# Layer 1 moved to two-chunk groups, with per-trip rings for the Vector engine's scalar operands and fewer waits in its edge loop

A Trainium2 kernel in raw Bass, reviewed for correctness before it was run.

## The reference

~~~python
import numpy as np
import jax
import jax.numpy as jnp
def _softmax(x, axis=-1):
    return jax.nn.softmax(x, axis=axis)
def _gelu(x):
    return jax.nn.gelu(x, approximate=True)
def _silu(x):
    return jax.nn.silu(x)
def _sigmoid(x):
    return jax.nn.sigmoid(x)
def _layernorm(x, axis=-1, eps=1e-05):
    m = jnp.mean(x, axis=axis, keepdims=True)
    v = jnp.var(x, axis=axis, keepdims=True)
    return (x - m) / jnp.sqrt(v + eps)
def _scatter_add(tgt, idx, src, axis=0):
    return tgt.at[idx].add(src)
def _segment_sum(src, seg, n):
    return jax.ops.segment_sum(src, seg, n)
kernel_name = 'mk_gnn_resnorm_d2_gnn_r8_466ef2'
def setup_inputs(seed: int=0):
    np.random.seed(seed)
    _w = jnp.asarray
    def _rec_inputs():
        import jax
        import jax.numpy as jnp
        _gk = jax.random.key(seed)
        x = -0.0002117 + 1 * jax.random.normal(jax.random.fold_in(_gk, 1), (6250, 512), jnp.float32)
        _s = jax.random.randint(jax.random.fold_in(_gk, 2), (50000,), 0, 6250, jnp.int32)
        _d = jax.random.randint(jax.random.fold_in(_gk, 3), (50000,), 0, 6250, jnp.int32)
        _loop = jnp.arange(6250, dtype=jnp.int32)
        src = jnp.concatenate([_s, _d, _loop])
        dst = jnp.concatenate([_d, _s, _loop])
        _o = jnp.argsort(dst, stable=True)
        src = src[_o]
        dst = dst[_o]
        return (x, src, dst)
    x, src, dst = _rec_inputs()
    def _L0_gnn_setup():
        import jax, jax.numpy as jnp
        import numpy as np
        N_NODES = 6250
        key = jax.random.key(seed)
        ks = jax.random.split(key, 5)
        d_in, d_out = (512, 512)
        n_edges = 100000
        x = jax.random.normal(ks[0], (N_NODES, d_in), dtype=jnp.float32)
        edge_index = jax.random.randint(ks[1], (2, n_edges), 0, N_NODES, dtype=jnp.int64)
        s = 1.0 / np.sqrt(d_in)
        W_l = jax.random.uniform(ks[2], (d_out, d_in), dtype=jnp.float32, minval=-s, maxval=s)
        b_l = jax.random.uniform(ks[3], (d_out,), dtype=jnp.float32, minval=-s, maxval=s)
        W_r = jax.random.uniform(ks[4], (d_out, d_in), dtype=jnp.float32, minval=-s, maxval=s)
        return {'x': x, 'edge_index': edge_index, 'W_l': W_l, 'b_l': b_l, 'W_r': W_r}
    _L0_gnn_all = _L0_gnn_setup()
    _L0_gnn_in = {k: v for k, v in _L0_gnn_all.items() if k in ('W_l', 'b_l', 'W_r')}
    del _L0_gnn_all
    def _L1_gnn_setup():
        import jax, jax.numpy as jnp
        import numpy as np
        N_NODES = 1250
        N_EDGES = 20000
        DIM = 512
        LN_EPS = 1e-05
        key = jax.random.key(seed)
        ks = jax.random.split(key, 6)
        scale = 1.0 / np.sqrt(DIM)
        h = jax.random.normal(ks[0], (N_NODES, DIM), dtype=jnp.float32)
        edge_index = jax.random.randint(ks[1], (2, N_EDGES), 0, N_NODES, dtype=jnp.int32)
        W_self = jax.random.normal(ks[2], (DIM, DIM), dtype=jnp.float32) * scale
        b_self = jnp.zeros((DIM,), dtype=jnp.float32)
        W_neigh = jax.random.normal(ks[3], (DIM, DIM), dtype=jnp.float32) * scale
        b_neigh = jnp.zeros((DIM,), dtype=jnp.float32)
        ln_gamma = jnp.ones((DIM,), dtype=jnp.float32)
        ln_beta = jnp.zeros((DIM,), dtype=jnp.float32)
        return {'h': h, 'edge_index': edge_index, 'W_self': W_self, 'b_self': b_self, 'W_neigh': W_neigh, 'b_neigh': b_neigh, 'ln_gamma': ln_gamma, 'ln_beta': ln_beta}
    _L1_gnn_all = _L1_gnn_setup()
    _L1_gnn_in = {k: v for k, v in _L1_gnn_all.items() if k in ('W_self', 'b_self', 'W_neigh', 'b_neigh', 'ln_gamma', 'ln_beta')}
    del _L1_gnn_all
    return {'x': x, 'src': src, 'dst': dst, 'L0_gnn_W_l': _L0_gnn_in['W_l'], 'L0_gnn_b_l': _L0_gnn_in['b_l'], 'L0_gnn_W_r': _L0_gnn_in['W_r'], 'L1_gnn_W_self': _L1_gnn_in['W_self'], 'L1_gnn_b_self': _L1_gnn_in['b_self'], 'L1_gnn_W_neigh': _L1_gnn_in['W_neigh'], 'L1_gnn_b_neigh': _L1_gnn_in['b_neigh'], 'L1_gnn_ln_gamma': _L1_gnn_in['ln_gamma'], 'L1_gnn_ln_beta': _L1_gnn_in['ln_beta']}
def reference(x, src, dst, L0_gnn_W_l, L0_gnn_b_l, L0_gnn_W_r, L1_gnn_W_self, L1_gnn_b_self, L1_gnn_W_neigh, L1_gnn_b_neigh, L1_gnn_ln_gamma, L1_gnn_ln_beta):
    import jax
    import jax.numpy as jnp
    def _L0_gnn_ref(x, edge_index, W_l, b_l, W_r):
        import jax, jax.numpy as jnp
        import numpy as np
        N_NODES = 6250
        x_l = x @ W_l.T + b_l
        src, dst = (edge_index[0], edge_index[1])
        agg = jax.ops.segment_sum(x_l[src], dst, num_segments=N_NODES)
        deg = jax.ops.segment_sum(jnp.ones_like(src, dtype=x.dtype), dst, num_segments=N_NODES)
        out_l = agg / jnp.maximum(deg, 1.0)[:, None]
        out_r = x @ W_r.T
        return out_l + out_r
    def _L1_gnn_ref(h, edge_index, W_self, b_self, W_neigh, b_neigh, ln_gamma, ln_beta):
        import jax, jax.numpy as jnp
        import numpy as np
        N_NODES = 1250
        N_EDGES = 20000
        DIM = 512
        LN_EPS = 1e-05
        n = h.shape[0]
        src = edge_index[0]
        dst = edge_index[1]
        msg = h[dst] @ W_neigh.T + b_neigh
        neigh = jax.ops.segment_sum(msg, src, num_segments=n)
        deg = jax.ops.segment_sum(jnp.ones(src.shape, h.dtype), src, num_segments=n)
        deg = jnp.maximum(deg, 1.0)
        neigh = neigh / deg[:, None]
        out = jax.nn.relu(h @ W_self.T + b_self + neigh)
        x = h + out
        mean = jnp.mean(x, axis=-1, keepdims=True)
        var = jnp.mean(jnp.square(x - mean), axis=-1, keepdims=True)
        return (x - mean) * jax.lax.rsqrt(var + LN_EPS) * ln_gamma + ln_beta
    edge_index = jnp.stack([src, dst])
    x = _layernorm(x + _L0_gnn_ref(x, edge_index, L0_gnn_W_l, L0_gnn_b_l, L0_gnn_W_r), axis=-1)
    x = _layernorm(x + _L1_gnn_ref(x, edge_index, L1_gnn_W_self, L1_gnn_b_self, L1_gnn_W_neigh, L1_gnn_b_neigh, L1_gnn_ln_gamma, L1_gnn_ln_beta), axis=-1)
    return x
_drawn_inputs = setup_inputs
def setup_inputs(seed=0):
    import zlib
    import numpy as np
    out = dict(_drawn_inputs(seed))
    spreads = {'L1_gnn_b_self': (0.0, 0.268),
     'L1_gnn_b_neigh': (0.0, 0.27),
     'L1_gnn_ln_gamma': (1.0, 0.2),
     'L1_gnn_ln_beta': (0.0, 0.1)}
    factors = {}
    for name, (base, spread) in spreads.items():
        noise = np.random.default_rng([zlib.crc32(name.encode()), seed]).standard_normal(out[name].shape)
        drawn = base * np.exp(spread * noise) if base else spread * noise
        out[name] = jnp.asarray(drawn.astype(out[name].dtype))
    for name, factor in factors.items():
        out[name] = (out[name] * factor).astype(out[name].dtype)
    return out
~~~

## The kernel before

This version passed the check below.

Parts that the change does not touch are left out, as marked.

~~~python
import concourse.bass as bass
from concourse import mybir
from contextlib import ExitStack
P = 128
def gnn_two_layers(nc, x, src, dst, w_l_t, b_l, w_r_t, w_self_t, b_self, w_neigh_t, b_neigh, gamma, beta, out):
    f32, f16, bf16, i32 = mybir.dt.float32, mybir.dt.float16, mybir.dt.bfloat16, mybir.dt.int32
    ALU, ACT, AX = mybir.AluOpType, mybir.ActivationFunctionType, mybir.AxisListType
    ds = bass.ds
    N, D = x.shape
    E = src.shape[0]
    T = -(-N // P)
    LAST = N - (T - 1) * P
    KC = D // P
    U = 16
    H = U // 2
    EC = -(-(-(-E // P)) // U) * U
    EFULL, EREST = E // EC, E - E // EC * EC
    GROUP = (2, 1)
    GROUPS = [-(-(-(-E // (P * g)) + T - 1) * g // U) * U // g for g in GROUP]
    assert -(-E // P) + T <= GROUPS[1]
    CHUNKS = [n * g for n, g in zip(GROUPS, GROUP)]
    WIN = P * GROUP[0]
    NWIN = -(-E // WIN)
    WB = 4
    WP = NWIN // WB
    WREST = E - (NWIN - 1) * WIN
    assert WB * WP == NWIN and GROUPS[0] <= 512 and NWIN + T - 1 <= GROUPS[0]
    CW = max(CHUNKS)
    EPS = 1e-5
    GB = 8
    SB = 8
    PB = 4
    TW = 2 * D + 4
    XS = 14
    HS = 10
    assert D ** 0.5 * 2 ** HS < 65504
    BATCH = 7
    NOWHERE = 8191
    assert NOWHERE // P >= T
    assert T % BATCH == 0 and BATCH <= GB
    ctx = ExitStack()
    with ctx:
        def sb(name, shape, dt):
            return ctx.enter_context(nc.sbuf_tensor(name, shape, dt))
        def sem(name):
            return ctx.enter_context(nc.semaphore(name))
        tri = sb("tri", [P, P], f32)
        ones = sb("ones", [P, P], f32)
        ident = sb("ident", [P, P], f32)
        iota_node = sb("iota_node", [P, P], f16)
        iota_chunk = sb("iota_chunk", [P, CW], f16)
        iota_bin = sb("iota_bin", [P, T], f32)
        eps = sb("eps", [P, 1], f32)
        zeros = sb("zeros", [P, D + 1], f32)
        edges = sb("edges", [P, 2, EC], i32)
        flat = sb("flat", [P, 6 * EC], f32)
        inta, intb = (flat[:, k * EC:(k + 1) * EC].bitcast(i32) for k in (0, 1))
        val1, val2, run, pos = (flat[:, k * EC:(k + 1) * EC] for k in (2, 3, 4, 5))
        hi, lo = run, pos
        W4 = "p (b j) -> p b j"
        win_i = [flat[0:WP, k * WB * WIN:(k + 1) * WB * WIN].rearrange(W4, b=WB).bitcast(i32) for k in (0, 1)]
        win_f = [flat[0:WP, k * WB * WIN:(k + 1) * WB * WIN].rearrange(W4, b=WB) for k in (2, 3)]
        win_t = flat[0:WP, 4 * WB * WIN:4 * WB * WIN + WB * P].rearrange(W4, b=WB)
        binf = sb("binf", [P, EC], f16)
        mask = sb("mask", [P, EC], f16)
        totals = sb("totals", [P, T], f32)
        nch = sb("nch", [P, T], f32)
        nchi = sb("nchi", [P, T], i32)
        cend = sb("cend", [P, T], f32)
        cstart = sb("cstart", [P, T], f32)
        base = sb("base", [P, T], f32)
        cs_col = sb("cs_col", [T, 1], f32)
        past_bins = sb("past_bins", [T, 1], f32)
        w_ti = sb("w_ti", [WP, 2, WB], i32)
        w_tf = sb("w_tf", [WP, 2, WB], f32)
        w_n = sb("w_n", [WP, WB], f32)
        w_0 = sb("w_0", [WP, WB], f32)
        w_1 = sb("w_1", [WP, WB], f32)
        w_d = sb("w_d", [WP, WB], f32)
        bad = sb("bad", [P, 1], f32)
        unsorted = sb("unsorted", [1, 1], i32)
        spot = sb("spot", [P, PB, P], f16)
        put1 = sb("put1", [P, PB, P], f16)
        put2 = sb("put2", [P, PB, P], f16)
        where = sb("where", [P, PB, CW], f16)
        w_hot = where[0:WP, :, :].bitcast(f32).rearrange("p a c -> p (a c)")[:, 0:WB * GROUPS[0]].rearrange(
            "p (b c) -> p b c", b=WB)
        past = where[0:T, :, :].bitcast(f32).rearrange("p a c -> p (a c)")[:, 0:CW]
        g_idx = [sb(f"g_idx{l}", [P, CHUNKS[l]], i32) for l in range(2)]
        g_loc = [sb(f"g_loc{l}", [P, CHUNKS[l]], f32) for l in range(2)]
        g_tile = [sb(f"g_tile{l}", [1, CHUNKS[0]], i32) for l in range(2)]
        dst_next = g_idx[1][:, 0:EC]
        idx_ring = sb("idx_ring", [P, U], i32)
        rows = sb("rows", [P, GB, TW], f16)
        onehot = sb("onehot", [P, SB, P], bf16)
        acc = sb("acc", [P, T, D + 1], f32)
        rdeg = sb("rdeg", [P, T], f32)
        has = sb("has", [P, T], f32)
        top = sb("top", [P, T], f32)
        scale = sb("scale", [P, T], f32)
        inv = sb("inv", [P, T], f32)
        w_a = sb("w_a", [P, KC, D], f32)
        w_b = sb("w_b", [P, KC, D], f32)
        vec = [where[:, :, :].bitcast(f32).rearrange("p a c -> p (a c)")[:, k * D:(k + 1) * D] for k in range(3)]
        vec += [edges[:, :, :].bitcast(f32).rearrange("p a c -> p (a c)")[:, k * D:(k + 1) * D] for k in range(2)]
        OB = 4
        plain = rows[:, :, :].rearrange("p b w -> p (b w)")
        own = plain[:, 0:2 * OB * D].bitcast(f32).rearrange("p (b d) -> p b d", b=OB)
        res = plain[:, 2 * OB * D:2 * (OB + 2) * D].bitcast(f32).rearrange("p (b d) -> p b d", b=2)
        assert 2 * (OB + 2) * D <= 6 * TW
        res_tab = rows[:, 6:8, :]
        mean_nb = flat[:, 0:2 * D].rearrange("p (b d) -> p b d", b=2)
        t_nb = flat[:, 2 * D:4 * D].rearrange("p (b d) -> p b d", b=2)
        t_own = flat[:, 4 * D:6 * D].rearrange("p (b d) -> p b d", b=2)
        r, y = flat[:, 6 * D:7 * D], flat[:, 7 * D:8 * D]
        st = sb("st", [P, 6], f32)
        mv = sb("mv", [P, 2], f32)
        sd = sb("sd", [P, 1], f32)
        rs = sb("rs", [P, 1], f32)
        ps = ctx.enter_context(nc.psum_tensor("ps", [P, 8, 512], f32))
        tables = [nc.dram_tensor(f"table{l}", [T * P, TW], f16, kind="Internal").ap() for l in range(2)]
        h_dram = nc.dram_tensor("h_scratch", [T * P, D], f32, kind="Internal").ap()
        s_pad = sem("s_pad")
        s_edges = sem("s_edges")
        s_wins = sem("s_wins")
        s_vec = sem("s_vec")
        s_x = [sem(f"s_x{k}") for k in range(5)]
        s_iota = sem("s_iota")
        s_sel = sem("s_sel")
        s_const = sem("s_const")
        s_w = sem("s_w")
        v = sem("v")
        s_scale = sem("s_scale")
        s_high = sem("s_high")
        s_low = sem("s_low")
        s_tail = sem("s_tail")
        s_tab = [sem(f"s_tab{k}") for k in range(BATCH)]
        s_zero = sem("s_zero")
        s_wn = sem("s_wn")
        s_w0 = sem("s_w0")
        s_whot = sem("s_whot")
        s_win = sem("s_win")
        s_flag = sem("s_flag")
        v_gen = sem("v_gen")
        lists = {0: {}, 1: {}}
        for l in range(2):
            for name in ("tot", "cnt", "cs", "cscol", "cscp", "past", "tile", "spot", "where", "put", "placed", "list"):
                lists[l][name] = sem(f"s_{name}{l}")
        s_idx = sem("s_idx")
        s_row = [sem(f"s_row{k}") for k in range(GB)]
        s_hot = sem("s_hot")
        s_mm = sem("s_mm")
        s_acc = sem("s_acc")
        s_deg = sem("s_deg")
        s_own = [sem(f"s_own{k}") for k in range(OB)]
        s_mean = sem("s_mean")
        s_tr = sem("s_tr")
        s_tc = sem("s_tc")
        s_proj = sem("s_proj")
        s_var = sem("s_var")
        s_sd = sem("s_sd")
        s_hi = sem("s_hi")
        s_tails = sem("s_tails")
        s_res = sem("s_res")
        s_st = [sem(f"s_st{k}") for k in range(2)]
        block = ctx.enter_context(nc.Block())
        XG = 12
        def chunk0(layer):
            return layer * CHUNKS[0]
        def group0(layer):
            return layer * GROUPS[0]
        def slot_tiles(slots, k):
            return (T - 1 - k) // slots + 1
        def stored(layer, t, k):
            n = (t - k) // 2 + 1
            return 32 * n if layer == 0 else 32 * slot_tiles(2, k) + 16 * n
        def loaded(layer, t, k):
            return 16 * (layer * slot_tiles(OB, k) + (t - k) // OB + 1)
        def over_tiles(eng, body):
            for t in range(OB):
                body(t, t)
            with eng.Fori(1, T // OB - 1) as i:
                for k in range(OB):
                    body(OB * i + k, k)
            for t in range(T // OB * OB - OB, T):
                body(t, t % OB)
        def mod2(t, k):
            return k % 2
        @block.sync
        def _(sp):
            sp.wait_ge(s_pad, 3)
            for a, given in enumerate((src, dst)):
                sp.dma_start(edges[0:EFULL, a, :], given[0:EFULL * EC].rearrange("(p c) -> p c", c=EC)).then_inc(s_edges, 16)
                sp.dma_start(edges[EFULL:EFULL + 1, a, 0:EREST],
                             given[EFULL * EC:E].rearrange("(p c) -> p c", p=1)).then_inc(s_edges, 16)
            sp.dma_start(dst_next[0:EFULL, :], dst[1:EFULL * EC + 1].rearrange("(p c) -> p c", c=EC)).then_inc(s_edges, 16)
            sp.dma_start(dst_next[EFULL:EFULL + 1, 0:EREST - 1],
                         dst[EFULL * EC + 1:E].rearrange("(p c) -> p c", p=1)).then_inc(s_edges, 16)
            for a, given in enumerate((src, dst)):
                n = WP * WIN
                for b in range(WB - 1):
                    sp.dma_start(win_i[a][:, b, :], given[b * n:(b + 1) * n].rearrange("(p j) -> p j", j=WIN)).then_inc(s_wins, 16)
                sp.dma_start(win_i[a][0:WP - 1, WB - 1, :],
                             given[(WB - 1) * n:(NWIN - 1) * WIN].rearrange("(p j) -> p j", j=WIN)).then_inc(s_wins, 16)
                sp.dma_start(win_i[a][WP - 1:WP, WB - 1, 0:WREST],
# ... lines 206 to 216 left out
            for layer in range(2):
# ... lines 218 to 228 left out
                def load(t, k, n=P):
                    sp.dma_start(own[0:n, k, :], source[ds(t * P, n), :] if not isinstance(t, int)
                                 else source[t * P:t * P + n, :]).then_inc(s_own[k], 16)
                def tile(t, k, load_next=True):
                    n = LAST if layer == 1 and isinstance(t, int) and t == T - 1 else P
                    sp.wait_ge(s_res, layer * T + t + 1)
                    rows_of = (lambda a: a[t * P:t * P + n, :]) if isinstance(t, int) else (lambda a: a[ds(t * P, n), :])
                    sp.dma_start(rows_of(target), res[0:n, k % 2, :]).then_inc(s_st[k % 2], 16)
                    if layer == 0:
                        sp.dma_start(rows_of(tables[1]), res_tab[0:n, k % 2, :]).then_inc(s_st[k % 2], 16)
                    if not isinstance(t, int) or t + OB < T:
                        last = isinstance(t, int) and t + OB == T - 1
                        load(t + OB, k, LAST if last and layer == 0 else P)
                sp.wait_ge(s_mm, chunk0(layer) + CHUNKS[layer])
                for t in range(OB):
                    load(t, t)
# ... lines 245 to 248 left out
        def _(pool):
            nc.gpsimd.iota(iota_node[:], pattern=[[1, P]], base=0, channel_multiplier=0,
                           allow_small_or_imprecise_dtypes=True).then_inc(s_iota, 1)
            nc.gpsimd.iota(iota_chunk[:], pattern=[[1, CW]], base=0, channel_multiplier=0,
                           allow_small_or_imprecise_dtypes=True).then_inc(s_iota, 1)
            nc.gpsimd.iota(iota_bin[:], pattern=[[1, T]], base=0, channel_multiplier=0,
# ... lines 255 to 277 left out
            for layer in range(2):
# ... lines 279 to 281 left out
                else:
# ... lines 283 to 287 left out
                    for k in range(2):
                        pool.wait_ge(s_st[k], stored(0, T - 1 - (T - 1 - k) % 2, k))
                def gathers(i, first=False):
                    for k in range(U):
                        if k % H == 0:
                            pool.wait_ge(s_idx, (layer * CHUNKS[0]) // H + 2 * i + k // H + 1)
                        if not (first and k < GB):
                            used = chunk0(layer) + U * i + k - GB + 1
                            if not isinstance(used, int):
                                used = pool.to_reg(used)
                            pool.wait_ge(s_sel, 2)
                            pool.wait_ge(s_mm, used)
                        nc.gpsimd.indirect_dma_start(
                            out=rows[:, k % GB, :], out_offset=None, in_=tables[layer][:, :],
                            in_offset=bass.IndirectOffsetOnAxis(ap=idx_ring[:, k:k + 1], axis=0),
                        ).then_inc(s_row[k % GB], 16)
                gathers(0, first=(layer == 0))
                with pool.Fori(1, CHUNKS[layer] // U) as i:
                    gathers(i)
        @block.vector
        def _(dve):
            V = nc.vector
# ... lines 310 to 343 left out
            for b in range(WB):
                V.tensor_scalar(win_t[:, b, :], ones[0:WP, :], w_d[:, b:b + 1], None, ALU.mult)
                link(V.tensor_scalar(w_hot[:, b, :], iota_chunk[0:WP, 0:GROUPS[0]], w_0[:, b:b + 1], None, ALU.is_ge))
                V.scalar_tensor_tensor(w_hot[:, b, :], iota_chunk[0:WP, 0:GROUPS[0]], w_1[:, b:b + 1],
                                       w_hot[:, b, :], ALU.is_lt, ALU.mult).then_inc(s_whot, 1)
            dve.wait_ge(s_flag, 2)
# ... lines 350 to 359 left out
            dve.wait_ge(s_win, 1)
            tile_of = pos[:, 0:GROUPS[0]]
            link(V.tensor_tensor(tile_of, ps[:, 1, 0:GROUPS[0]], iota_chunk[:, 0:GROUPS[0]], ALU.add))
            link(V.tensor_scalar(tile_of, tile_of, float(T - 1), 0.0, ALU.min, ALU.max))
            link(V.tensor_copy(g_tile[0][:, 0:GROUPS[0]], tile_of[0:1, :]))
            for s in range(2):
                link(V.tensor_copy(g_idx[0][:].rearrange(group, g=2)[:, :, s], ps[:, 2 + s, 0:GROUPS[0]]))
                link(V.scalar_tensor_tensor(g_loc[0][:].rearrange(group, g=2)[:, :, s], tile_of, -float(P),
                                            ps[:, 4 + s, 0:GROUPS[0]], ALU.mult, ALU.add))
            dve.wait_ge(s_scale, 1)
            def low(i, first=False):
                for k in range(BATCH):
                    dve.wait_ge(s_high, BATCH * i + k + 1)
# ... lines 373 to 378 left out
            def prepare(layer):
                key, other, s = edges[:, 1 - layer, :], edges[:, layer, :], lists[layer]
                g = GROUP[layer]
                link(V.tensor_scalar(inta, key, 7, None, ALU.arith_shift_right))
                link(V.tensor_copy(binf[:], inta))
# ... lines 384 to 388 left out
                def count(b):
                    link(V.tensor_scalar(mask[:], binf[:], iota_bin[:, ds(b, 1)], 0.0, ALU.is_equal, ALU.add,
                                         accum_out=totals[:, ds(b, 1)]))
                loop(T, 1, count)
# ... lines 393 to 404 left out
                dve.wait_ge(s["cscp"], 1)
                V.tensor_scalar(past, iota_chunk[0:T, :], cs_col[:, 0:1], None, ALU.is_ge).then_inc(s["past"], 1)
                dve.wait_ge(s["past"], 1)
                def place(b):
                    link(V.tensor_scalar(mask[:], binf[:], iota_bin[:, ds(b, 1)], None, ALU.is_equal))
                    link(V.tensor_tensor_scan(run, mask[:], mask[:], base[:, ds(b, 1)], ALU.add, ALU.bypass))
                    link(V.tensor_tensor(run, run, mask[:], ALU.mult))
                    link(V.tensor_tensor(pos, pos, run, ALU.add))
                loop(T, 4, place)
                link(V.tensor_copy(inta, pos))
                link(V.tensor_scalar(intb, inta, 7, None, ALU.arith_shift_right))
                link(V.tensor_copy(hi, intb))
                link(V.tensor_scalar(intb, inta, 127, None, ALU.bitwise_and))
                link(V.tensor_copy(lo, intb))
                dve.wait_ge(s["tile"], 1)
                n = GROUPS[layer]
                half = n // 2
                V.tensor_copy(g_tile[layer][:, 0:n].rearrange("p (h c) -> p h c", h=2),
                              ps[0:1, 0:2, 0:half]).then_inc(s["list"], 1)
            def unpack(layer):
                s, n = lists[layer], CHUNKS[layer]
                dve.wait_ge(s["placed"], EC)
                halves = "p (h c) -> p h c"
                v2i, v2h = (flat[:, k * 1024:k * 1024 + n].bitcast(i32) for k in (0, 1))
                link(V.tensor_copy(v2i.rearrange(halves, h=2), ps[:, 2:4, 0:n // 2]))
                link(V.tensor_scalar(v2h, v2i, 8, None, ALU.arith_shift_right))
                link(V.scalar_tensor_tensor(g_idx[layer][:].rearrange(halves, h=2), ps[:, 0:2, 0:n // 2], 8.0,
                                            v2h.rearrange(halves, h=2), ALU.mult, ALU.add))
                link(V.tensor_scalar(v2h, v2i, 255, None, ALU.bitwise_and))
                link(V.tensor_scalar(g_loc[layer][:], v2h, -1.0, None, ALU.add))
            dve.wait_ge(s_flag, 3)
            flag = dve.value_load(unsorted[0:1, 0:1], min_val=0, max_val=1)
            with dve.If(flag > 0):
                outer, steps[0], chain[0] = steps[0], 0, v_gen
                prepare(0)
                def bin_column(c, k, first=False):
                    s = lists[0]
                    col = PB * c + k
                    if not first:
                        dve.wait_ge(s["placed"], col - PB + 1)
                    V.tensor_scalar(put1[:, k, :], iota_node[:], lo[:, ds(col, 1)], val1[:, ds(col, 1)],
                                    ALU.is_equal, ALU.mult)
                    V.tensor_scalar(put2[:, k, :], iota_node[:], lo[:, ds(col, 1)], val2[:, ds(col, 1)],
                                    ALU.is_equal, ALU.mult)
                    V.tensor_scalar(where[:, k, 0:CHUNKS[0]], iota_chunk[:, 0:CHUNKS[0]], hi[:, ds(col, 1)], None,
                                    ALU.is_equal).then_inc(s["where"], 1)
                for k in range(PB):
                    bin_column(0, k, first=True)
                with dve.Fori(1, EC // PB) as c:
                    for k in range(PB):
                        bin_column(c, k)
                unpack(0)
                steps[0], chain[0] = outer, v
            prepare(1)
            def hand_over(layer, i, half):
                V.tensor_copy(idx_ring[:, half * H:half * H + H],
                              g_idx[layer][:, ds(i * U + half * H, H)]).then_inc(s_idx, 1)
            def hot(layer, i, k, first):
                n = chunk0(layer) + U * i + k
                dve.wait_ge(s_row[k % GB], 16 * (chunk0(layer) // GB + (U // GB) * i + k // GB + 1))
                if not (first and k < SB):
                    dve.wait_ge(s_mm, n - SB + 1)
                V.tensor_scalar(onehot[:, k % SB, :], iota_node[:], g_loc[layer][:, ds(U * i + k, 1)],
                                rows[:, k % GB, 2 * D:2 * D + 2].bitcast(f32), ALU.is_equal, ALU.mult).then_inc(s_hot, 1)
            def add(layer, i, q, first=False):
                g = GROUP[layer]
                done = group0(layer) + U // g * i + q
                tile = dve.value_load(g_tile[layer][0:1, ds(U // g * i + q, 1)], min_val=0, max_val=T - 1)
                if not (first and q == 0):
                    dve.wait_ge(s_acc, done)
                dve.wait_ge(s_mm, chunk0(layer) + U * i + g * (q + 1))
                part = ps[:, 4 + 2 * (q % 2):6 + 2 * (q % 2), :].rearrange("p b c -> p (b c)")[:, 0:D + 1]
                tile_acc = acc[:, ds(tile, 1), :].rearrange("p o d -> p (o d)")
                V.tensor_tensor(tile_acc, tile_acc, part, ALU.add).then_inc(s_acc, 1)
            def spots(i, k, first):
                s, col = lists[1], U * i + k
                if not (first and k < PB):
                    dve.wait_ge(s["put"], col - PB + 1)
                V.tensor_scalar(spot[:, k % PB, :], iota_node[:], lo[:, ds(col, 1)], None,
                                ALU.is_equal).then_inc(s["spot"], 1)
                if not (first and k < PB):
                    dve.wait_ge(s["placed"], col - PB + 1)
                V.tensor_scalar(where[:, k % PB, 0:CHUNKS[1]], iota_chunk[:, 0:CHUNKS[1]], hi[:, ds(col, 1)], None,
                                ALU.is_equal).then_inc(s["where"], 1)
            def chunks(layer, i, first=False, last=False, place=False):
                g = GROUP[layer]
                for k in range(U):
                    if k == 0:
                        hand_over(layer, i, 1)
                    if k == H and not last:
                        hand_over(layer, i + 1, 0)
                    if place:
                        spots(i, k, first)
                    hot(layer, i, k, first and layer == 0)
                    if k % g == g - 1 and k // g >= 1:
                        add(layer, i, k // g - 1, first and layer == 0)
                add(layer, i, U // g - 1)
            for layer in range(2):
                iters = CHUNKS[layer] // U
                if layer == 0:
                    hand_over(0, 0, 0)
                    dve.wait_ge(s_zero, 7)
                    chunks(0, 0, first=True, place=True)
                    with dve.Fori(1, EC // U) as i:
                        chunks(0, i, place=True)
                    with dve.Fori(EC // U, iters - 1) as i:
                        chunks(0, i)
                    chunks(0, iters - 1, last=True)
                    unpack(1)
                else:
                    hand_over(1, 0, 0)
                    dve.wait_ge(s_zero, 7 + T)
                    chunks(1, 0, first=True)
                    with dve.Fori(1, iters - 1) as i:
                        chunks(1, i)
                    chunks(1, iters - 1, last=True)
                dve.wait_ge(s_acc, group0(layer) + GROUPS[layer])
                link(V.tensor_scalar(rdeg[:], acc[:, :, D], 1.0, None, ALU.max))
                link(V.tensor_scalar(has[:], acc[:, :, D], 1.0, None, ALU.min))
                V.reciprocal(rdeg[:], rdeg[:]).then_inc(s_deg, 1)
                if layer == 0:
                    dve.wait_ge(s_vec, 16 * 5)
                    for k in range(2):
                        V.memset(res_tab[:, k, 2 * D:2 * D + 2].bitcast(f32), 2.0 ** -HS)
                        V.memset(res_tab[:, k, 2 * D + 2:2 * D + 4].bitcast(bf16), 2.0 ** HS)
                begun, per = steps[0], (6, 11)[layer]
                def norm_stats(dest, n):
                    V.bn_stats(st[:], dest).then_inc(v, 1)
                    steps[0] += 1
                    now = steps[0] if isinstance(steps[0], int) else dve.to_reg(steps[0])
                    dve.wait_ge(s_edges, 96)
                    dve.wait_ge(v, now)
                    V.bn_aggr(mv[:], st[:]).then_inc(s_var, 1)
                    dve.wait_ge(s_var, n + 1)
                    dve.wait_ge(s_sd, n + 1)
                    link(V.reciprocal(rs[:], sd[:]))
                def tile(t, k):
                    g = layer * T + t
                    steps[0] = begun + t * per
                    part, slot = ps[:, 4 + 2 * (k % 2), :], k % 2
                    dve.wait_ge(s_proj, g + 1)
                    if not (isinstance(t, int) and t < 2):
                        free = stored(layer, t - 2, slot)
                    else:
                        free = stored(0, T - 1 - (T - 1 - slot) % 2, slot) if layer else None
                    if layer == 0:
                        link(V.scalar_tensor_tensor(r, vec[0], has[:, ds(t, 1)], part, ALU.mult, ALU.add))
                        link(V.tensor_tensor(r, r, own[:, k, :], ALU.add))
                        norm_stats(r, t)
                        if free is not None:
                            dve.wait_ge(s_st[slot], free)
                        link(V.tensor_scalar(res[:, slot, :], r, mv[:, 0:1], rs[:, 0:1], ALU.subtract, ALU.mult))
# ... lines 557 to 559 left out
                    else:
# ... lines 561 to 568 left out
                        norm_stats(y, T + 2 * t + 1)
                        if free is not None:
                            dve.wait_ge(s_st[slot], free)
                        V.tensor_scalar(res[:, slot, :], y, mv[:, 0:1], rs[:, 0:1], ALU.subtract,
                                        ALU.mult).then_inc(s_res, 1)
                    if isinstance(t, int):
                        assert steps[0] == begun + (t + 1) * per, (steps[0], begun, t)
                over_tiles(dve, tile)
        @block.tensor
        def _(pe):
# ... lines 579 to 589 left out
            for bank, lhs in ((1, win_t), (2, win_f[0]), (3, win_f[0]), (4, win_f[1]), (5, win_f[1])):
                at = bank % 2 * P if bank > 1 else 0
                for b in range(WB):
                    last = mm(ps[:, bank, 0:GROUPS[0]], lhs[:, b, at:at + P], w_hot[:, b, :],
                              start=(b == 0), stop=(b == WB - 1))
            last.then_inc(s_win, 1)
            def prepare(layer):
# ... lines 597 to 602 left out
                pe.wait_ge(s["past"], 1)
                half = GROUPS[layer] // 2
                for b in range(2):
                    last = mm(ps[0:1, b, 0:half], past_bins[:, 0:1], past[:, b * half:(b + 1) * half],
                              start=True, stop=True)
                last.then_inc(s["tile"], 1)
                pe.wait_ge(s["list"], 1)
            def place(layer, col, k, start=False, stop=False):
                s, half = lists[layer], CHUNKS[layer] // 2
                pe.wait_ge(s["where"], col + 1)
                if layer:
                    pe.wait_ge(s["put"], col + 1)
                for n, put in enumerate((put1, put2)):
                    for b in range(2):
                        last = mm(ps[:, 2 * n + b, 0:half], put[:, k % PB, :],
                                  where[:, k % PB, b * half:(b + 1) * half], start=start, stop=stop)
                last.then_inc(s["placed"], 1)
            pe.wait_ge(s_flag, 3)
            flag = pe.value_load(unsorted[0:1, 0:1], min_val=0, max_val=1)
            with pe.If(flag > 0):
                prepare(0)
                for k in range(PB):
                    place(0, k, k, start=(k == 0))
                with pe.Fori(1, EC // PB - 1) as c:
                    for k in range(PB):
                        place(0, PB * c + k, k)
                for k in range(PB):
                    place(0, EC - PB + k, k, stop=(k == PB - 1))
            prepare(1)
            def sums(layer, i, first=False, placing=None):
                g = GROUP[layer]
                for k in range(U):
                    if placing is not None:
                        place(1, U * i + k, k, start=(placing == "first" and k == 0),
                              stop=(placing == "last" and k == U - 1))
                    q = k // g
                    bank = 4 + 2 * (q % 2)
                    n = chunk0(layer) + U * i + k
                    pe.wait_ge(s_hot, n + 1)
                    if k % g == 0 and not (first and q < 2):
                        pe.wait_ge(s_acc, group0(layer) + U // g * i + q - 1)
                    start, stop = k % g == 0, k % g == g - 1
                    lhs, row = onehot[:, k % SB, :], rows[:, k % GB, :]
                    mm(ps[:, bank, :], lhs, row[:, 0:D], start=start, stop=False)
                    mm(ps[:, bank, :], lhs, row[:, D:2 * D], start=False, stop=stop)
                    mm(ps[:, bank + 1, 0:1], lhs, row[:, 2 * D + 2:2 * D + 4].bitcast(bf16)[:, 0:1],
                       start=start, stop=stop).then_inc(s_mm, 1)
            for layer in range(2):
                iters = CHUNKS[layer] // U
                if layer == 0:
                    sums(0, 0, first=True, placing="first")
                    with pe.Fori(1, EC // U - 1) as i:
                        sums(0, i, placing="middle")
# ... lines 656 to 658 left out
                else:
                    with pe.Fori(0, iters) as i:
                        sums(1, i)
                pe.wait_ge(s_acc, group0(layer) + GROUPS[layer])
                pe.wait_ge(s_w, 32 * (layer + 1))
                def turn(t, k):
                    g = layer * T + t
                    pe.wait_ge(s_mean, g + 1)
                    if not (isinstance(g, int) and g == 0):
                        pe.wait_ge(s_tc, g)
                    for j in range(KC):
# ... lines 670 to 674 left out
                def tile(t, k):
                    g = layer * T + t
                    if not (isinstance(t, int) and t == T - 1):
                        turn(t + 1, k + 1)
                    pe.wait_ge(s_tc, g + 1)
                    if not (isinstance(g, int) and g < 2):
                        pe.wait_ge(s_res, g - 1)
                    for n, (lhs, w) in enumerate(((t_nb, w_a), (t_own, w_b))):
                        for j in range(KC):
                            last = mm(ps[:, 4 + 2 * (k % 2), :], lhs[:, k % 2, j * P:(j + 1) * P], w[:, j, :],
                                      start=(n == 0 and j == 0), stop=(n == 1 and j == KC - 1))
                    last.then_inc(s_proj, 1)
                turn(0, 0)
                over_tiles(pe, tile)
        @block.scalar
        def _(act):
            act.wait_ge(s_const, 2)
            act.wait_ge(s_scale, 1)
            def high(i, first=False):
                for k in range(BATCH):
                    if not first:
                        act.wait_ge(s_tab[k], 16 * i)
                    nc.scalar.activation(rows[:, k, 0:D], acc[:, ds(BATCH * i + k, 1), 0:D].rearrange("p o d -> p (o d)"),
                                         ACT.Copy, scale=inv[:, ds(BATCH * i + k, 1)]).then_inc(s_high, 1)
            high(0, first=True)
            with act.Fori(1, T // BATCH) as i:
                high(i)
            def puts(c, first=False):
                s = lists[1]
                for k in range(PB):
                    col = PB * c + k
                    act.wait_ge(s["spot"], col + 1)
                    if not first:
                        act.wait_ge(s["placed"], col - PB + 1)
                    nc.scalar.activation(put1[:, k, :], spot[:, k, :], ACT.Copy, scale=val1[:, ds(col, 1)])
                    nc.scalar.activation(put2[:, k, :], spot[:, k, :], ACT.Copy,
                                         scale=val2[:, ds(col, 1)]).then_inc(s["put"], 1)
            puts(0, first=True)
            with act.Fori(1, EC // PB) as c:
                puts(c)
            for layer in range(2):
                act.wait_ge(s_deg, layer + 1)
                def mean(t, k):
                    g = layer * T + t
                    if not (isinstance(g, int) and g < 2):
                        act.wait_ge(s_tr, g - 1)
                    nc.scalar.activation(mean_nb[:, k % 2, :], acc[:, ds(t, 1), 0:D].rearrange("p o d -> p (o d)"),
                                         ACT.Copy, scale=rdeg[:, ds(t, 1)]).then_inc(s_mean, 1)
                def turned(t, k):
                    g = layer * T + t
                    act.wait_ge(s_tr, g + 1)
                    if not (isinstance(g, int) and g < 2):
                        act.wait_ge(s_proj, g - 1)
                    nc.scalar.activation(t_nb[:, k % 2, :], ps[:, 0, :], ACT.Copy)
                    nc.scalar.activation(t_own[:, k % 2, :], ps[:, 1, :], ACT.Copy).then_inc(s_tc, 1)
                def tile(t, k):
                    if not (isinstance(t, int) and t + 2 >= T):
                        mean(t + 2, k)
                    if not (isinstance(t, int) and t + 1 >= T):
                        turned(t + 1, k + 1)
                    nv = layer + 1
# ... lines 736 to 742 left out
def kernel(x, src, dst, L0_gnn_W_l, L0_gnn_b_l, L0_gnn_W_r, L1_gnn_W_self, L1_gnn_b_self, L1_gnn_W_neigh,
# ... lines 744 to 753 left out
    for name, a in given:
        a = np.ascontiguousarray(a)
        arrays[f"in_{name}"] = a
        args.append(nc.dram_tensor(f"in_{name}", a.shape, mybir.dt.from_np(a.dtype), kind="ExternalInput").ap())
    out = nc.dram_tensor("out_0", arrays["in_x"].shape, mybir.dt.float32, kind="ExternalOutput").ap()
# ... lines 759 to 762 left out
~~~

## The change

The second layer now sums two 128-edge chunks in PSUM before each add into `acc`, as the first layer already did, so it makes 464 adds where it made 880. The per-partition scalars of the edge loop (`g_loc`, `lo`, `hi`) are copied a half or a whole trip at a time into `loc_ring`, `lo_ring` and `hi_ring`, so that each one-hot instruction reads a fixed address. Waits that other waits already imply are dropped: the gather's semaphore stands for the free `onehot` slot, and `placed` stands for `put`.

~~~diff
--- before.py
+++ after.py
@@ -14,11 +14,11 @@
     U = 16
     H = U // 2
     EC = -(-(-(-E // P)) // U) * U
     EFULL, EREST = E // EC, E - E // EC * EC
-    GROUP = (2, 1)
+    GROUP = (2, 2)
     GROUPS = [-(-(-(-E // (P * g)) + T - 1) * g // U) * U // g for g in GROUP]
-    assert -(-E // P) + T <= GROUPS[1]
+    assert all((E + T * (P * g - 1)) // (P * g) <= n for n, g in zip(GROUPS, GROUP))
     CHUNKS = [n * g for n, g in zip(GROUPS, GROUP)]
     WIN = P * GROUP[0]
     NWIN = -(-E // WIN)
     WB = 4
@@ -90,8 +90,11 @@
         g_loc = [sb(f"g_loc{l}", [P, CHUNKS[l]], f32) for l in range(2)]
         g_tile = [sb(f"g_tile{l}", [1, CHUNKS[0]], i32) for l in range(2)]
         dst_next = g_idx[1][:, 0:EC]
         idx_ring = sb("idx_ring", [P, U], i32)
+        loc_ring = sb("loc_ring", [P, U], f32)
+        lo_ring = sb("lo_ring", [P, U], f32)
+        hi_ring = sb("hi_ring", [P, U], f32)
         rows = sb("rows", [P, GB, TW], f16)
         onehot = sb("onehot", [P, SB, P], bf16)
         acc = sb("acc", [P, T, D + 1], f32)
         rdeg = sb("rdeg", [P, T], f32)
@@ -146,8 +149,9 @@
         for l in range(2):
             for name in ("tot", "cnt", "cs", "cscol", "cscp", "past", "tile", "spot", "where", "put", "placed", "list"):
                 lists[l][name] = sem(f"s_{name}{l}")
         s_idx = sem("s_idx")
+        s_ring = sem("s_ring")
         s_row = [sem(f"s_row{k}") for k in range(GB)]
         s_hot = sem("s_hot")
         s_mm = sem("s_mm")
         s_acc = sem("s_acc")
@@ -456,16 +460,16 @@
                 unpack(0)
                 steps[0], chain[0] = outer, v
             prepare(1)
             def hand_over(layer, i, half):
+                V.tensor_copy(loc_ring[:, half * H:half * H + H], g_loc[layer][:, ds(i * U + half * H, H)])
                 V.tensor_copy(idx_ring[:, half * H:half * H + H],
                               g_idx[layer][:, ds(i * U + half * H, H)]).then_inc(s_idx, 1)
             def hot(layer, i, k, first):
                 n = chunk0(layer) + U * i + k
                 dve.wait_ge(s_row[k % GB], 16 * (chunk0(layer) // GB + (U // GB) * i + k // GB + 1))
-                if not (first and k < SB):
-                    dve.wait_ge(s_mm, n - SB + 1)
-                V.tensor_scalar(onehot[:, k % SB, :], iota_node[:], g_loc[layer][:, ds(U * i + k, 1)],
+                assert SB == GB
+                V.tensor_scalar(onehot[:, k % SB, :], iota_node[:], loc_ring[:, k:k + 1],
                                 rows[:, k % GB, 2 * D:2 * D + 2].bitcast(f32), ALU.is_equal, ALU.mult).then_inc(s_hot, 1)
             def add(layer, i, q, first=False):
                 g = GROUP[layer]
                 done = group0(layer) + U // g * i + q
@@ -477,23 +481,27 @@
                 tile_acc = acc[:, ds(tile, 1), :].rearrange("p o d -> p (o d)")
                 V.tensor_tensor(tile_acc, tile_acc, part, ALU.add).then_inc(s_acc, 1)
             def spots(i, k, first):
                 s, col = lists[1], U * i + k
-                if not (first and k < PB):
-                    dve.wait_ge(s["put"], col - PB + 1)
-                V.tensor_scalar(spot[:, k % PB, :], iota_node[:], lo[:, ds(col, 1)], None,
-                                ALU.is_equal).then_inc(s["spot"], 1)
+                if k == 0:
+                    V.tensor_copy(lo_ring[:], lo[:, ds(U * i, U)])
+                    V.tensor_copy(hi_ring[:], hi[:, ds(U * i, U)]).then_inc(s_ring, 1)
+                    dve.wait_ge(s_ring, i + 1)
                 if not (first and k < PB):
                     dve.wait_ge(s["placed"], col - PB + 1)
-                V.tensor_scalar(where[:, k % PB, 0:CHUNKS[1]], iota_chunk[:, 0:CHUNKS[1]], hi[:, ds(col, 1)], None,
+                V.tensor_scalar(spot[:, k % PB, :], iota_node[:], lo_ring[:, k:k + 1], None,
+                                ALU.is_equal).then_inc(s["spot"], 1)
+                V.tensor_scalar(where[:, k % PB, 0:CHUNKS[1]], iota_chunk[:, 0:CHUNKS[1]], hi_ring[:, k:k + 1], None,
                                 ALU.is_equal).then_inc(s["where"], 1)
             def chunks(layer, i, first=False, last=False, place=False):
                 g = GROUP[layer]
                 for k in range(U):
                     if k == 0:
                         hand_over(layer, i, 1)
+                        dve.wait_ge(s_idx, (layer * CHUNKS[0]) // H + 2 * i + 1)
                     if k == H and not last:
                         hand_over(layer, i + 1, 0)
+                        dve.wait_ge(s_idx, (layer * CHUNKS[0]) // H + 2 * i + 2)
                     if place:
                         spots(i, k, first)
                     hot(layer, i, k, first and layer == 0)
                     if k % g == g - 1 and k // g >= 1:
~~~

## The check

The check is the build for the chip, then a run in the instruction-level simulator with its race detector on. The run must end, and the outputs must be finite and agree with the reference within bounds. The ways it can end:

A. it passes
B. a data race: two accesses to the same memory (SBUF, PSUM or DRAM) that nothing orders, a PSUM bank conflict among them
C. a semaphore race: a wait that different increments can meet, or an increment or clear that is not ordered with a wait and can change what the wait sees
D. deadlock or hang: instructions wait on each other for ever, whether the build finds the cycle, the simulator stops, or the run times out
E. NaN or inf turns up in an output or on the way
F. wrong values: finite, but they differ from the reference by more than the check allows
G. a read of memory that was never written or still holds another tile's data, or an access out of bounds
H. the build refuses the kernel: no space, an operand or instruction that the hardware rules do not allow, or a check of the builder such as low-precision accumulation
I. the chip stops the program with an error

## The review, before the run

**Sizes.** E = 106250, T = 49, EC = 832. With g = 2, `GROUPS[1]` = 464 and `CHUNKS[1]` = 928. The new assert gives (106250 + 49·255)//256 = 463 ≤ 464, so every group fits. In `place`, `half` is 464 columns, inside one 512-column bank. `unpack` needs 928 ≤ 1024 columns per scratch piece. Chunk numbers up to 927 are exact in the f16 `iota_chunk`. SBUF grows by about 576 bytes per partition, to about 207 kB by a rough sum, against about 213 kB usable.

**Counts.** `s_idx` gets 1 + 58 + 57 = 116 increments in layer 0, which equals 928//8, the base used for layer 1. `s_mm` starts layer 1 at 928 and `s_acc` at 464. `s_row` uses 928//8 = 116 rounds. `sums`, `add`, `gathers` and the SP wait all take their numbers from `chunk0` and `group0`. Both layers run 58 trips. Banks 4/5 and 6/7 alternate by `q % 2` behind `s_acc`, as layer 0 already did.

**List building with g = 2.** `prepare(1)` now takes g = 2, a setting that only the conditional `prepare(0)` had. The shown parts use `GROUPS[layer]` for the tile list and 128-edge chunks for `hi` and `lo`. The lines that use `g` are not shown, so a small risk of wrong values remains. Empty slots decode to `loc` = −1 and match no node.

**`onehot` without the `s_mm` wait.** The gather into the same slot waits for `s_mm` ≥ n − GB + 1 before it is issued, and `hot` waits for that gather's `s_row`. With `assert SB == GB` this is the removed condition, reached through Pool and the DMA. The first eight chunks need no wait.

**`spot` without the `put` wait.** PE's `place` waits for `put` ≥ col + 1 before it raises `placed`. So `placed` ≥ col − PB + 1 implies that ScalarE has finished reading the old `spot`. The wait sat before `where` already and has only moved up a line. PE needs only earlier columns to satisfy it, so there is no cycle.

**`lo_ring` and `hi_ring`.** The reads follow `dve.wait_ge(s_ring, i + 1)`, and the second copy carries the increment for both. Before they are overwritten, the previous trip's final `add` has waited for chunk 15's matmuls. Those follow `place` of column 15, which needed both `spot` and `where`. This is ordered.

**`loc_ring` reads.** Columns 0–7 are covered by `s_idx` ≥ 2i + 1, and columns 8–15 by ≥ 2i + 2. In the last trip the second wait is skipped, because it sits under `if k == H and not last`. `hot` still waits for `s_row`, and Pool issued that gather only after `s_idx` ≥ 2i + 2. The increment comes from the `idx_ring` copy that follows the `loc_ring` copy on the same engine. The chain is closed.

**`loc_ring` overwrite, the least trusted place.** At k = 8, `hand_over(layer, i + 1, 0)` rewrites columns 0–7. The newest wait before it is in `add(2)`, for chunks 0–5. The reads by `hot(6)` and `hot(7)` therefore have no semaphore before the copy. All three are Vector instructions in program order, and the copy is a later writer behind earlier readers. The Trainium skill's VectorE page reports stale data for a same-engine read after a write. It reports nothing for a write after a read. In-order execution should keep the values right. Only a detector that demands a semaphore for this case would object. Columns 8–15 are safe, since the trip's last `add` waits for all 16 chunks.

**Other.** Both pointer scalars in `hot` are f32. Adding two chunks in PSUM does not harm precision. One more semaphore is within the limit.

Chances: A 0.64, B 0.21, C 0.02, D 0.03, E 0.01, F 0.04, G 0.02, H 0.03, I 0.00.

Forecast: A

## The result

The version failed with a data race.

~~~text
RaceCondition: Single-core race (core 0)
WRITE(loc_ring) without proper synchronization with prior op READ(loc_ring) which is DVE instruction #393, but this WRITE is only synchronized with DVE instructions through #390.
Prior Instruction I-1661 : DVE TensorScalarPtr wait:S[s_row6]>=16 out=[dt.bfloat16@onehot_set+768:[[1024, 128], [1, 128]]] in=[dt.float16@iota_node_set:[[128, 128], [1, 128]], dt.float32@loc_ring_set+6:[[16, 128], [1, 1]], dt.float32@rows_set+3596:[[4112, 128], [1, 1]]] op0=AluOpType.is_equal reverse0=False op1=AluOpType.mult reverse1=False apply_transpose=False is_tensor_scalar_addr=False is_scalar_tensor_tensor=False is_tensor_tensor_scan=False negate_second_output=False  update:S[s_hot]++1
Current Instruction I-1685 : DVE TensorCopy out=[dt.float32@loc_ring_set:[[16, 128], [1, 8]]] in=[dt.float32@g_loc0_set+16:[[928, 128], [1, 8]]] 
~~~

## The repair

A later version passed the same check. Against the failing version:

~~~diff
--- before.py
+++ after.py
@@ -477,30 +477,34 @@
                 if not (first and q == 0):
                     dve.wait_ge(s_acc, done)
                 dve.wait_ge(s_mm, chunk0(layer) + U * i + g * (q + 1))
                 part = ps[:, 4 + 2 * (q % 2):6 + 2 * (q % 2), :].rearrange("p b c -> p (b c)")[:, 0:D + 1]
                 tile_acc = acc[:, ds(tile, 1), :].rearrange("p o d -> p (o d)")
                 V.tensor_tensor(tile_acc, tile_acc, part, ALU.add).then_inc(s_acc, 1)
             def spots(i, k, first):
                 s, col = lists[1], U * i + k
                 if k == 0:
+                    if not first:
+                        dve.wait_ge(s["where"], U * i)
                     V.tensor_copy(lo_ring[:], lo[:, ds(U * i, U)])
                     V.tensor_copy(hi_ring[:], hi[:, ds(U * i, U)]).then_inc(s_ring, 1)
                     dve.wait_ge(s_ring, i + 1)
                 if not (first and k < PB):
                     dve.wait_ge(s["placed"], col - PB + 1)
                 V.tensor_scalar(spot[:, k % PB, :], iota_node[:], lo_ring[:, k:k + 1], None,
                                 ALU.is_equal).then_inc(s["spot"], 1)
                 V.tensor_scalar(where[:, k % PB, 0:CHUNKS[1]], iota_chunk[:, 0:CHUNKS[1]], hi_ring[:, k:k + 1], None,
                                 ALU.is_equal).then_inc(s["where"], 1)
             def chunks(layer, i, first=False, last=False, place=False):
                 g = GROUP[layer]
                 for k in range(U):
+                    if k % H == 0 and not (first and layer == 0 and k == 0):
+                        dve.wait_ge(s_hot, chunk0(layer) + U * i + k)
                     if k == 0:
                         hand_over(layer, i, 1)
                         dve.wait_ge(s_idx, (layer * CHUNKS[0]) // H + 2 * i + 1)
                     if k == H and not last:
                         hand_over(layer, i + 1, 0)
                         dve.wait_ge(s_idx, (layer * CHUNKS[0]) // H + 2 * i + 2)
                     if place:
                         spots(i, k, first)
                     hot(layer, i, k, first and layer == 0)
@@ -514,18 +518,19 @@
                     dve.wait_ge(s_zero, 7)
                     chunks(0, 0, first=True, place=True)
                     with dve.Fori(1, EC // U) as i:
                         chunks(0, i, place=True)
                     with dve.Fori(EC // U, iters - 1) as i:
                         chunks(0, i)
                     chunks(0, iters - 1, last=True)
                     unpack(1)
                 else:
+                    dve.wait_ge(s_hot, CHUNKS[0])
                     hand_over(1, 0, 0)
                     dve.wait_ge(s_zero, 7 + T)
                     chunks(1, 0, first=True)
                     with dve.Fori(1, iters - 1) as i:
                         chunks(1, i)
                     chunks(1, iters - 1, last=True)
                 dve.wait_ge(s_acc, group0(layer) + GROUPS[layer])
                 link(V.tensor_scalar(rdeg[:], acc[:, :, D], 1.0, None, ALU.max))
                 link(V.tensor_scalar(has[:], acc[:, :, D], 1.0, None, ALU.min))
~~~

## Which parts matter

Each of these was run through the same check:

- only the part of the repair at lines 486 to 486 (from `V.tensor_copy(lo_ring[:], lo[:, ds(U * i, U)])`) of the failing version: failed with a data race, as before
- only the part of the repair at lines 498 to 498 (from `if k == 0:`) of the failing version: passed the check
- only the part of the repair at lines 523 to 523 (from `hand_over(1, 0, 0)`) of the failing version: failed with a data race, as before

## Why

The fault is the reuse of `loc_ring` at `k == H`. In `chunks`, `hand_over(layer, i + 1, 0)` copies the next trip's scalars over columns 0–7. `hot` for chunks 6 and 7 of the current trip has read those columns, and no semaphore shows that these reads have ended.

The message names the place. The write has input `g_loc0_set+16` and fills eight columns from column 0. That is `hand_over(0, 1, 0)`, called in trip 0 at k = 8. The prior read uses `loc_ring_set+6`, `onehot_set+768` (6·128) and `wait:S[s_row6]>=16`, so it is `hot(0, 0, 6)`.

Vector code order from there is `hot(6)`, the `spot` and `where` writes of column 7, `hot(7)`, `add` for group 2, then the copy. The last waits before the copy are in that `add`:
- `dve.wait_ge(s_mm, chunk0(layer) + U * i + g * (q + 1))` asks for 6, so chunks 0–5 are finished and `hot(5)` with them.
- `dve.wait_ge(s_acc, done)` asks for 2, so the `add` of group 1 is finished. That `add` stands after `hot(5)`.

The `spot` and `where` writes of column 6 come next, and then `hot(6)`. If the numbering counts only datapath instructions, the `add` of group 1 is #390 and `hot(6)` is #393, as printed. `hot(7)` is exposed in the same way, but the tool stopped at the first read.

The `dve.wait_ge(s_idx, ...)` at k = 8 stands after the copy and, in layer 0, asks for 2i + 2, a count that the `hand_over` at k = 0 reaches. It orders the later reads of columns 8–15 behind that earlier copy and does nothing for the earlier reads of columns 0–7. The version before had no such hazard, because `hot` read `g_loc`, which the edge loop does not rewrite.

The repair's cure is `dve.wait_ge(s_hot, chunk0(layer) + U * i + k)`. At k = 8 of trip 0 it asks for 8, so the one-hots of chunks 0–7 have completed before columns 0–7 are replaced. It cannot block for ever: all those instructions precede it in the same queue and need nothing after it. It is a real completion order and does not merely hide the pair from the detector. Run alone, this part passed.

The other two parts, run alone, failed as before, and the passing run shows that the check does not need them once the `s_hot` line is in:
- The wait on `s["where"]` guards `lo_ring` and `hi_ring`. The last `add` of the previous trip already waits for all 16 chunks, so `hot(15)` and everything before it on the Vector engine is finished.
- `dve.wait_ge(s_hot, CHUNKS[0])` before `hand_over(1, 0, 0)` asks for 928. The last `add` of layer 0 already waited for `s_mm` at 928, which implies it.

By the same argument the k = 0 half of the deciding line looks redundant. A wait at k = 8 only was not run.

The rest of the change has no part in the fault. The race is in layer 0, whose group size was 2 before. The removed `s_mm` wait in `hot` was skipped for k < `SB` in trip 0, and in later trips at k = 7 it asked only for chunks before the current trip, so keeping it would not have ordered these reads. The `put` wait concerns `spot` alone.

The evidence does not settle whether any value would have been wrong, since the check stopped at the race.

## On a chip

Probably only the checker objects: in code order the `add` stands between `hot(7)` and the copy, and the copy comes after both readers in one in-order queue. The Trainium skill's VectorE page measures stale reads for a same-engine read after a write and says nothing of a write after a read, so harm is neither shown nor ruled out.

## The review in hindsight

The review found the exact fault and chose another letter. Under the `loc_ring` overwrite it wrote that "The reads by `hot(6)` and `hot(7)` therefore have no semaphore before the copy", which is what the tool's message reports for `hot(6)`.

The step that went wrong is the conclusion drawn from "In-order execution should keep the values right. Only a detector that demands a semaphore for this case would object." It answered whether the values would survive. The check, however, runs with a race detector on, and its letter B asks only whether something orders the accesses. It took program order on one engine as probably enough for that detector, without a line about the detector to support it.

The code pointed the other way. `norm_stats` waits on `v` between `V.bn_stats` and `V.bn_aggr`, two adjacent Vector instructions. In `place`, each instruction that reads or rewrites `mask` and `run` is wrapped in `link`. The body of `link` is not printed, and most of these pairs are a read after a write, so this is a hint and not proof that program order alone does not satisfy the check for a write after a read.

The closures of `lo_ring`, `hi_ring` and columns 8–15 hold by the code: the previous trip's last `add` waits for all 16 chunks. No run tests them alone, because the k = 0 half of the `s_hot` line also stands before those overwrites.

## What to carry to other kernels

When a buffer that is written once is replaced by a small ring, look at each overwrite and name the wait that proves the last reads are over, even when reader and writer share an engine. This race detector did not accept program order on the Vector engine as that proof; here it accepted a wait on the readers' own completion semaphore, at the count of the last reader. Count how far the newest earlier wait reaches: here it covered six of the eight columns' reads. A wait placed after the overwrite does not order the earlier reads before it.
